# A change to a kernel

A Trainium2 kernel in raw Bass. Each change is traced through the code before it is run; then its result is given, and at the end why.

## The inputs

From the reference program:

~~~python
kernel_name = 'mk_early_fusion_d1_tok_img768_r4_edd465'
~~~

The reference program's inputs, by name, type and shape:

~~~text
x: float32 [32, 112, 112, 3]
txt: float32 [32, 32, 192]
L0_tok_gamma: float32 [3840]
L0_tok_beta: float32 [3840]
L0_tok_W: float32 [3840, 192]
L0_tok_b: float32 [192]
L0_attn_w_qkv: float32 [576, 192]
L0_attn_w_proj: float32 [192, 192]
L0_attn_b_proj: float32 [192]
L0_ffn_ln1_g: float32 [192]
L0_ffn_ln1_b: float32 [192]
L0_ffn_qkv_w: float32 [576, 192]
L0_ffn_proj_w: float32 [192, 192]
L0_ffn_proj_b: float32 [192]
L0_ffn_ln2_g: float32 [192]
L0_ffn_ln2_b: float32 [192]
L0_ffn_gate_w: float32 [8, 192]
L0_ffn_gate_b: float32 [8]
L0_ffn_w1: float32 [8, 768, 192]
L0_ffn_b1: float32 [8, 768]
L0_ffn_w2: float32 [8, 192, 768]
L0_ffn_b2: float32 [8, 192]
~~~

## The kernel

This version passes the check below. Parts that the changes do not touch are left out, as marked.

~~~python
from contextlib import ExitStack
import concourse.bass as bass
from concourse import mybir
ALU = mybir.AluOpType
ACT = mybir.ActivationFunctionType
AX = mybir.AxisListType
F32 = mybir.dt.float32
U32 = mybir.dt.uint32
I32 = mybir.dt.int32
IMAGES = 32
SIDE = 7
PATCHES = SIDE * SIDE
TEXT = 32
SEQ = PATCHES + TEXT
DIM = 192
# ... lines 16 to 31 left out
PAIR = 2 * PATCHES
PAIRS = IMAGES // 2
BN = 6
EXPERTS = 8
TOP = 2
HIDDEN = 768
HIDDEN_CHUNKS = HIDDEN // 128
TOKENS = IMAGES * SEQ
TILE = 128
REGION = TOKENS + TILE
TILES = (TOP * TOKENS + EXPERTS * (TILE - 1)) // TILE
ROW = DIM + 2
NOWHERE = 1 << 20
LOGIT_AT, RANK_AT = 200, 216
# ... lines 46 to 49 left out
COMBINE = 8
def build(nc, t):
    with ExitStack() as ctx:
        def sb(name, shape, dt=F32):
            return ctx.enter_context(nc.sbuf_tensor(name, shape, dt))
        def sem(name):
            return ctx.enter_context(nc.semaphore(name))
        stream = sb("stream", [SEQ, IMAGES, DIM])
        ident = sb("ident", [128, 128])
        ones = sb("ones", [128, 128])
# ... lines 60 to 65 stand in the diff
        w_halo = sb("w_halo", [KC, FEATURE_CHUNKS - CENTER_CHUNKS, DIM])
        gain = sb("gain", [KC, SHIFTS * CENTER_CHUNKS + 2])
        shift = sb("shift", [KC, SHIFTS * CENTER_CHUNKS + 2])
        w_scaled = arena_b[0:KC, :].rearrange("k (s c d) -> k s c d", s=SHIFTS, c=CENTER_CHUNKS)
# ... lines 70 to 81 left out
        mv_k = sb("mv_k", [PAIR, 2, 3, 2])
        mv = sb("mv", [PAIR, PAIRS, 3, 2])
        stat = sb("stat", [PAIR, 8, PAIRS])
        raw = sb("raw", [PAIR, PAIRS, DIM])
# ... lines 86 to 88 left out
        k_one = sb("k_one", [128, 1])
        bn_x = sb("bn_x", [SEQ, 2, BN])
        mv_x = sb("mv_x", [SEQ, 2, 2])
        veps = sb("veps", [SEQ, 2, 1])
# ... lines 93 to 98 stand in the diff
        v1 = sb("v1", [SEQ, 2, HEADS, HEAD + 1])
        mpad = sb("mpad", [SEQ, 2, GROUPS, ROWS, SLOT])
        qm = sb("qm", [128, 2, GROUPS, SEQ])
        probs = sb("probs", [SEQ, 2, ROWS, GROUPS, SEQ])
# ... lines 103 to 105 left out
        inner = sb("inner", [SEQ, IMAGES, DIM])
        affine = sb("affine", [KC, 2, 2, CHUNKS])
        w_gate = sb("w_gate", [KC + 1, CHUNKS, EXPERTS])
        bn_t = sb("bn_t", [SEQ, 2, BN])
# ... lines 110 to 115 stand in the diff
        before = sb("before", [SEQ, SEQ])
        iota = sb("iota", [SEQ, TOP, EXPERTS])
        region = sb("region", [SEQ, EXPERTS])
        logit = sb("logit", [SEQ, 2, EXPERTS])
        best = sb("best", [SEQ, 2, 8])
        best_at = sb("best_at", [SEQ, 2, 8], U32)
        chosen = sb("chosen", [SEQ, 2, TOP])
        mask = sb("mask", [SEQ, 2, TOP, EXPERTS])
        hits = sb("hits", [SEQ, 2, EXPERTS])
        seen = sb("seen", [SEQ, 2, EXPERTS])
        gap = sb("gap", [SEQ, 2, 1])
        egap = sb("egap", [SEQ, 2, 1])
        esum = sb("esum", [SEQ, 2, 1])
        place = sb("place", [SEQ, 2, EXPERTS])
        placed = sb("placed", [SEQ, 2, TOP, EXPERTS])
        slot_f = sb("slot_f", [SEQ, 2, TOP])
        slot = sb("slot", [SEQ, 2, TOP], U32)
        dest = sb("dest", [SEQ, TOP])
        rows = sb("rows", [SEQ, 2, TOP, ROW])
        padding = sb("padding", [TILE, ROW])
        cnt = sb("cnt", [1, EXPERTS])
        cnt_i = sb("cnt_i", [1, EXPERTS], I32)
        need = sb("need", [1, EXPERTS])
        need_i = sb("need_i", [1, EXPERTS], I32)
        upto = sb("upto", [1, 2, EXPERTS])
        jota = sb("jota", [1, TILES])
        past = sb("past", [1, TILES, EXPERTS])
# ... lines 143 to 158 left out
        got = arena_a[0:SEQ, 0:2 * TOP * COMBINE * DIM].rearrange("s (p k b d) -> s p k b d", p=2, k=TOP, b=COMBINE)
        ps_s = ctx.enter_context(nc.psum_tensor("ps_s", [128, ROWS, 512], F32))
        ps_q = ctx.enter_context(nc.psum_tensor("ps_q", [128, 512], F32))
        ps_a = ctx.enter_context(nc.psum_tensor("ps_a", [128, 512], F32))
# ... lines 163 to 165 left out
        ident_zero = sem("ident_zero")
# ... lines 167 to 183 left out
        dve_step = sem("dve_step")
# ... lines 185 to 187 left out
        emb_moved = [sem(f"emb_moved{p}") for p in range(2)]
        stats_ready = sem("stats_ready")
        pool_step = sem("pool_step")
        norm_ready = sem("norm_ready")
        xn_ready = sem("xn_ready")
# ... lines 193 to 208 left out
        pr_ps = sem("pr_ps")
        res_done = sem("res_done")
        stored = sem("stored")
        bn_done = sem("bn_done")
        rec_done = sem("rec_done")
        route_in = sem("route_in")
# ... lines 215 to 221 stand in the diff
        logit_ps = sem("logit_ps")
        rank_ps = sem("rank_ps")
        logit_read = sem("logit_read")
        rank_read = sem("rank_read")
        route_step = sem("route_step")
        gap_ready = sem("gap_ready")
        egap_ready = sem("egap_ready")
        hits_ready = sem("hits_ready")
        rows_filled = sem("rows_filled")
        slots_ready = sem("slots_ready")
        place_step = sem("place_step")
        slot_step = sem("slot_step")
        att_done = sem("att_done")
        scattered = [sem(f"scattered{p}") for p in range(2)]
# ... lines 236 to 241 left out
        pT_ps = sem("pT_ps")
        pT_ready = sem("pT_ready")
        h_ps = sem("h_ps")
        h_ready = sem("h_ready")
# ... lines 246 to 251 stand in the diff
        summing = sem("summing")
        out_done = sem("out_done")
        block = ctx.enter_context(nc.Block())
        def pipeline(eng, step, lags):
            first, last = lags + lags % 2, IMAGES - 2
            for n in range(first):
                step(n, n % 2, n)
            with eng.Fori(first // 2, last // 2) as pair:
                step(pair * 2, 0, None)
                step(pair * 2 + 1, 1, None)
            for n in range(last, IMAGES + lags):
                step(n, n % 2, n)
        def runs(known, lag):
# ... lines 265 to 272 stand in the diff
            sp.dma_start(shift[:, :], t["shift"]).then_inc(small_in, 16)
            sp.dma_start(b_row[:, :], t["tok_b"]).then_inc(small_in, 16)
            sp.dma_start(w_halo[:, :, :], t["w_halo"]).then_inc(w_in, 16)
            sp.dma_start(w_center[:, :, :, :], t["w_center"]).then_inc(w_in, 16)
            def load(k, p, known):
                if known is None or known >= 2:
                    sp.wait_ge(pix_used, k - 1)
                    sp.wait_ge(emb_ps, k - 1)
                sp.dma_start(pix[:, p, :], t["pix"][k]).then_inc(pix_in[p], 16)
                sp.dma_start(pixT[:, p, :, :], t["pixT"][k]).then_inc(pixT_in[p], 16)
            for name, tile in (("affine", affine), ("gate", w_gate), ("before", before), ("iota", iota),
                               ("region", region), ("dest", dest), ("padding", padding), ("jota", jota)):
                sp.dma_start(tile[:], t[name]).then_inc(route_in, 16)
            for k in range(2):
                load(k, k, k)
            with sp.Fori(1, PAIRS // 2) as pair:
                k = pair * 2
# ... lines 290 to 297 stand in the diff
                                 raw[half_ * PATCHES:(half_ + 1) * PATCHES, k, :]).then_inc(emb_moved[p], 16)
            for k in range(2):
                move(k, k, k)
            with sp.Fori(1, PAIRS // 2) as pair:
                k = pair * 2
                move(k, 0, None)
                move(k + 1, 1, None)
            sp.wait_ge(tables, 3)
            sp.wait_ge(route_in, 16 * ROUTE_LOADS)
            for e in range(EXPERTS):
                count = sp.value_load(cnt_i[0:1, e:e + 1], min_val=0, max_val=TOKENS)
                sp.dma_start(t["routed"][bass.ds(count + e * REGION, TILE), :], padding[:, :]).then_inc(padded, 16)
            sp.dma_start(t["routed"][EXPERTS * REGION:EXPERTS * REGION + TILE, :], padding[:, :]).then_inc(padded, 16)
            sp.wait_ge(padded, 16 * (EXPERTS + 1))
            for p in range(2):
                sp.wait_ge(scattered[p], 16 * TOP * IMAGES // 2)
            def fetch(j, p, known):
# ... lines 315 to 326 stand in the diff
            for j in range(2):
                fetch(j, j, j)
            with sp.Fori(1, TILES // 2) as pair:
                fetch(pair * 2, 0, None)
                fetch(pair * 2 + 1, 1, None)
            for p in range(2):
                sp.wait_ge(ys_out[p], 16 * TILES // 2)
            for c in range(IMAGES // COMBINE):
                if c >= 2:
                    sp.wait_ge(summed, c - 1)
                for k in range(TOP):
                    sp.dma_start(got[:, c % 2, k], t["results"][k * TOKENS:(k + 1) * TOKENS, :]
                                 .rearrange("(b s) d -> s b d", s=SEQ)[:, c * COMBINE:(c + 1) * COMBINE, :])\
                        .then_inc(got_in[c % 2], 16)
            for c in range(IMAGES // COMBINE):
                sp.wait_ge(summed, c + 1)
                sp.dma_start(t["out"][c * COMBINE:(c + 1) * COMBINE].rearrange("b s d -> s b d"),
                             stream[:, c * COMBINE:(c + 1) * COMBINE, :]).then_inc(out_done, 16)
            sp.wait_ge(out_done, 16 * (IMAGES // COMBINE))
        @block.gpsimd
        def _(pool):
# ... lines 348 to 353 stand in the diff
            nc.gpsimd.affine_select(out=ident[:, :], in_=ident[:, :], compare_op=ALU.not_equal, fill=1.0,
                                    base=0, pattern=[[-1, 128]], channel_multiplier=1).then_inc(consts, 1)
            nc.gpsimd.memset(k_one[:, :], 0.0).then_inc(mpad_zero, 1)
# ... lines 357 to 367 left out
            nc.gpsimd.tensor_tensor(w_fold[:, CENTER_CHUNKS:, :], w_halo[:, :, :],
                                    gain[:, n:n + 2].unsqueeze(2).to_broadcast([KC, 2, DIM]), ALU.mult)\
                .then_inc(scaled_pool, 1)
            for s in (3, 4):
                nc.gpsimd.tensor_tensor(w_scaled[:, s], w_center[:, s],
                                        gain[:, s * CENTER_CHUNKS:(s + 1) * CENTER_CHUNKS].unsqueeze(2)
                                        .to_broadcast([KC, CENTER_CHUNKS, DIM]), ALU.mult).then_inc(scaled_pool, 1)
            pool.wait_ge(scaled_pool, 3)
            nc.gpsimd.tensor_tensor(w_scaled[:, 3], w_scaled[:, 3], w_scaled[:, 4], ALU.add).then_inc(scaled_pool, 1)
            pool.wait_ge(var_ready, 1)
# ... lines 378 to 386 stand in the diff
                    nonlocal steps
# ... lines 388 to 394 stand in the diff
                then(tt(veps[:, p], mv_x[:, p, 1:2], eps[0:SEQ, :], ALU.add))
                then(tt(rstd[:, p], veps[:, p], half[0:SEQ, 0:1], ALU.pow))
                then(tt(veps[:, p], mv_x[:, p, 0:1], rstd[:, p], ALU.mult))
                last = tt(nmr[:, p], veps[:, p], minus_one[0:SEQ, :], ALU.mult)
                if block:
                    then(last)
# ... lines 401 to 407 stand in the diff
            with pool.Fori(1, IMAGES // 2) as pair:
# ... lines 409 to 445 stand in the diff
                    in_=ys[:, p, :], in_offset=None, bounds_check=TOP * TOKENS - 1, oob_is_err=False)\
                    .then_inc(ys_out[p], 16)
            with pool.Fori(0, TILES // 2) as pair:
                send(pair * 2, 0)
                send(pair * 2 + 1, 1)
        @block.scalar
        def _(act):
            act.dma_start(stream[PATCHES:SEQ, :, :], t["txt"]).then_inc(text_in, 16)
# ... lines 454 to 462 left out
            def stage(k, p):
                act.wait_ge(emb_ps, k + 1)
                nc.scalar.copy(raw[:, k, :], (ps_q, ps_a)[p][0:PAIR, 0:DIM]).then_inc(emb_raw, 1)
            with act.Fori(0, PAIRS // 2) as pair:
                k = pair * 2
# ... lines 468 to 470 left out
            def normalize(block, i, p):
                act.wait_ge(norm_ready, i + block * IMAGES + 1)
                if block == 0:
                    nc.scalar.activation(xn[:, p], stream[:, i, :], ACT.Identity,
# ... lines 475 to 483 stand in the diff
                    act.wait_ge(aT_ps, n + base + 1)
                    src = ps_a[0:KC, 0:CHUNKS * SEQ].rearrange("k (c s) -> k c s", c=CHUNKS)
                    if block == 0:
                        nc.scalar.copy(aT[:, p], src).then_inc(aT_ready, 1)
                    else:
                        for c in range(CHUNKS):
                            last = nc.scalar.activation(aT[:, p, c], src[:, c], ACT.Identity,
                                                        bias=affine[:, 0, 1, c:c + 1], scale=affine[:, 0, 0, c:c + 1])
                        last.then_inc(aT_ready, 1)
                if runs(known, 1):
                    act.wait_ge(st_ps, n + base)
                    nc.scalar.activation(probs[:, 1 - p], ps_s[0:SEQ, :, 0:GROUPS * SEQ]
                                         .rearrange("k r (g q) -> k r g q", g=GROUPS),
                                         ACT.Exp, scale=HEAD ** -0.5).then_inc(p_ready, 1)
                if runs(known, 2):
# ... lines 499 to 501 left out
                if block and runs(known, 4):
                    act.wait_ge(gap_ready, n - 3)
                    nc.scalar.activation(egap[:, p], gap[:, p], ACT.Exp).then_inc(egap_ready, 1)
                if runs(known, 0):
                    act.wait_ge(qk_ps, n + base + 1)
                    nc.scalar.activation(qk[:, p], ps_q[:, 0:2 * GROUPS * SEQ]
                                         .rearrange("k (a g s) -> k a g s", a=2, g=GROUPS),
                                         ACT.Identity, bias=k_one[:, :]).then_inc(qk_ready, 1)
                if runs(known, -1):
                    normalize(block, n + 1, 1 - p)
                if block and runs(known, 3):
                    act.wait_ge(tT_ps, n - 2)
                    src = ps_a[0:KC, 0:CHUNKS * SEQ].rearrange("k (c s) -> k c s", c=CHUNKS)
                    for c in range(CHUNKS):
                        last = nc.scalar.activation(tT[0:KC, c], src[:, c], ACT.Identity,
                                                    bias=affine[:, 1, 1, c:c + 1], scale=affine[:, 1, 0, c:c + 1])
                    last.then_inc(tT_ready, 1)
                if block and runs(known, 4):
# ... lines 520 to 525 stand in the diff
                    last.then_inc(rows_filled, 1)
                if block and runs(known, 2):
# ... lines 528 to 534 stand in the diff
                pipeline(act, lambda n, p, known: step(b, n, p, known), lag_of(b))
            def expert(j, p):
                act.wait_ge(pT_ps, j + 1)
                for c in range(CHUNKS):
                    last = nc.scalar.activation(pT[0:KC, p, c], ps_a[0:KC, c * TILE:(c + 1) * TILE], ACT.Identity,
                                                bias=affine[:, 1, 1, c:c + 1], scale=affine[:, 1, 0, c:c + 1])
# ... lines 541 to 545 left out
            with act.Fori(0, TILES // 2) as pair:
                expert(pair * 2, 0)
                expert(pair * 2 + 1, 1)
        @block.vector
        def _(dve):
            steps = [0]
            def then(instruction):
                instruction.then_inc(dve_step, 1)
                steps[0] += 1
                dve.wait_ge(dve_step, steps[0])
# ... lines 556 to 559 left out
            for s in range(3):
                then(nc.vector.tensor_tensor(w_scaled[:, s], w_center[:, s],
                                             gain[:, s * CENTER_CHUNKS:(s + 1) * CENTER_CHUNKS].unsqueeze(2)
                                             .to_broadcast([KC, CENTER_CHUNKS, DIM]), ALU.mult))
                if s:
                    then(nc.vector.tensor_tensor(w_scaled[:, 0], w_scaled[:, 0], w_scaled[:, s], ALU.add))
# ... lines 566 to 572 stand in the diff
                for h in range(2):
                    nc.vector.bn_stats(bn_c[:, p, h * BN:(h + 1) * BN], tile[:, h * CENTER // 2:(h + 1) * CENTER // 2])\
                        .then_inc(dve_step, 1)
                nc.vector.bn_stats(bn_h[:, p, :], tile[:, CENTER:FEATURES]).then_inc(dve_step, 1)
                nc.vector.bn_stats(bn_e[:, p, 0:BN], own[:, 0:PATCH:PATCH - 1, :]).then_inc(dve_step, 1)
                nc.vector.bn_stats(bn_e[:, p, BN:2 * BN], own.rearrange("t r (w c) -> t r w c", c=CHANNELS)
# ... lines 579 to 597 stand in the diff
            d_h, d_e, d, nmean, var = (stat[:, j, :] for j in range(5))
            share = HALO / COPIED
            then(nc.vector.tensor_tensor(d_h, m_h, m_c, ALU.subtract))
            then(nc.vector.tensor_tensor(d_e, m_e, m_c, ALU.subtract))
            then(nc.vector.tensor_tensor(d, m_h, m_e, ALU.subtract))
            then(nc.vector.scalar_tensor_tensor(out=nmean, in0=d, scalar=-share, in1=m_c,
                                                op0=ALU.mult, op1=ALU.subtract))
            then(nc.vector.tensor_tensor(d_h, d_h, d_h, ALU.mult))
            then(nc.vector.tensor_tensor(d_e, d_e, d_e, ALU.mult))
            then(nc.vector.tensor_tensor(d_h, d_h, v_h, ALU.add))
            then(nc.vector.tensor_tensor(d_e, d_e, v_e, ALU.add))
            then(nc.vector.tensor_tensor(d_h, d_h, d_e, ALU.subtract))
            then(nc.vector.scalar_tensor_tensor(out=var, in0=d_h, scalar=share, in1=v_c, op0=ALU.mult, op1=ALU.add))
            then(nc.vector.tensor_scalar(d, d, share, None, ALU.mult))
            then(nc.vector.tensor_tensor(d, d, d, ALU.mult))
            then(nc.vector.tensor_tensor(var, var, d, ALU.subtract))
            nc.vector.tensor_scalar(stat[:, 6, :], var, 1e-3, None, ALU.add).then_inc(var_ready, 1)
            dve.wait_ge(rstd_ready, 1)
            dve.wait_ge(sums_out, 2)
            def finish(k):
                dve.wait_ge(emb_raw, k + 1)
                nc.vector.scalar_tensor_tensor(out=raw[:, k, :], in0=colsum[:, :], scalar=stat[:, 3:4, k],
                                               in1=raw[:, k, :], op0=ALU.mult, op1=ALU.add).then_inc(dve_step, 1)
                dve.wait_ge(dve_step, k + 1 + steps[0])
                nc.vector.scalar_tensor_tensor(out=raw[:, k, :], in0=raw[:, k, :], scalar=stat[:, 7:8, k],
                                               in1=bias_all[:, :], op0=ALU.mult, op1=ALU.add).then_inc(emb_done, 1)
            with dve.Fori(0, PAIRS // 2) as pair:
                k = pair * 2
# ... lines 626 to 651 stand in the diff
                nc.vector.tensor_tensor(mask[:, p], iota[:, :, :], chosen[:, p].unsqueeze(2)
# ... lines 653 to 663 stand in the diff
                                        .to_broadcast([SEQ, TOP, EXPERTS]), ALU.mult).then_inc(place_step, 1)
                dve.wait_ge(egap_ready, i + 1)
                nc.vector.tensor_scalar(esum[:, p], egap[:, p], 1.0, None, ALU.add).then_inc(place_step, 1)
                dve.wait_ge(place_step, 4 * i + 1)
                nc.vector.tensor_reduce(slot_f[:, p], placed[:, p], AX.X, ALU.add).then_inc(place_step, 1)
                if known is None or known >= 2:
                    dve.wait_ge(scattered[p], 16 * (i - p))
                dve.wait_ge(place_step, 4 * i + 2)
                nc.vector.reciprocal(rows[:, p, 0, DIM:DIM + 1], esum[:, p]).then_inc(place_step, 1)
                dve.wait_ge(place_step, 4 * i + 4)
                nc.vector.tensor_tensor(rows[:, p, 1, DIM:DIM + 1], rows[:, p, 0, DIM:DIM + 1], egap[:, p], ALU.mult)\
                    .then_inc(slot_step, 1)
                nc.vector.tensor_copy(rows[:, p, :, DIM + 1].bitcast(U32), dest[:, :]).then_inc(slot_step, 1)
                nc.vector.tensor_copy(slot[:, p], slot_f[:, p]).then_inc(slot_step, 1)
                dve.wait_ge(slot_step, 3 * i + 3)
                nc.vector.tensor_scalar(dest[:, :], dest[:, :], float(SEQ), None, ALU.add).then_inc(slots_ready, 1)
            nc.vector.memset(pT[KC:KC + 1, :, :, :], 1.0).then_inc(consts, 1)
            dve.wait_ge(emb_moved[0], 16 * PAIRS)
            dve.wait_ge(emb_moved[1], 16 * PAIRS)
# ... lines 683 to 685 left out
            dve.wait_ge(route_in, 16 * ROUTE_LOADS)
            def step(block, n, p, known):
                base = block * IMAGES
                if runs(known, 0):
# ... lines 690 to 719 stand in the diff
                    nc.vector.reciprocal(rec[:, 1 - p], av[:, :, HEAD:HEAD + 1]).then_inc(rec_done, 1)
                    dve.wait_ge(rec_done, n + base)
                    nc.vector.tensor_tensor(o[:, 1 - p], av[:, :, 0:HEAD],
# ... lines 723 to 737 stand in the diff
                count[0] += 1
                instruction.then_inc(table_step, 1)
                dve.wait_ge(table_step, count[0])
            dve.wait_ge(total_ps, 1)
            then(nc.vector.tensor_copy(cnt[:, :], ps_v[0:1, 0:EXPERTS]))
            nc.vector.tensor_copy(cnt_i[:, :], cnt[:, :]).then_inc(tables, 1)
            then(nc.vector.tensor_scalar(need[:, :], cnt[:, :], float(TILE - 1), None, ALU.add))
# ... lines 745 to 749 left out
            for d in (1, 2, 4):
                then(nc.vector.tensor_copy(upto[:, b, 0:d], upto[:, a, 0:d]))
                then(nc.vector.tensor_tensor(upto[:, b, d:], upto[:, a, d:], upto[:, a, 0:EXPERTS - d], ALU.add))
                a, b = b, a
            wide = [1, TILES, EXPERTS]
            then(nc.vector.tensor_tensor(past[:, :, :], upto[:, a].unsqueeze(1).to_broadcast(wide),
                                         jota[:, :].unsqueeze(2).to_broadcast(wide), ALU.is_le))
            then(nc.vector.tensor_reduce(tile_e[:, :], past[:, :, :], AX.X, ALU.add))
            then(nc.vector.tensor_tensor(past[:, :, :], past[:, :, :], need[:, :].unsqueeze(1).to_broadcast(wide),
                                         ALU.mult))
            then(nc.vector.tensor_reduce(tile_s[:, :], past[:, :, :], AX.X, ALU.add))
            then(nc.vector.tensor_tensor(tile_l[:, :], jota[:, :], tile_s[:, :], ALU.subtract))
            then(nc.vector.tensor_scalar(tile_s[:, :], tile_e[:, :], float(EXPERTS), float(TILE), ALU.is_lt, ALU.mult))
            then(nc.vector.tensor_tensor(tile_l[:, :], tile_l[:, :], tile_s[:, :], ALU.mult))
            then(nc.vector.tensor_scalar(tile_s[:, :], tile_e[:, :], float(REGION), None, ALU.mult))
            then(nc.vector.tensor_tensor(tile_l[:, :], tile_l[:, :], tile_s[:, :], ALU.add))
            nc.vector.tensor_copy(row_i[:, :], tile_l[:, :]).then_inc(tables, 1)
            then(nc.vector.tensor_scalar(tile_e[:, :], tile_e[:, :], float(EXPERTS - 1), None, ALU.min))
            nc.vector.tensor_copy(expert_i[:, :], tile_e[:, :]).then_inc(tables, 1)
            def scale(j, p, known):
                dve.wait_ge(y_ps, j + 1)
                dve.wait_ge(expert_in[p], 24 * (j - p) + 48)
                dve.wait_ge(picked_in[p], 8 * (j - p) + 16)
                nc.vector.tensor_tensor(y[:, p], (ps_q, ps_o)[p][:, 0:DIM], eb[:, p], ALU.add).then_inc(y_added, 1)
                dve.wait_ge(y_added, j + 1)
                if known is None or known >= 2:
                    dve.wait_ge(ys_out[p], 8 * (j - p))
                nc.vector.tensor_scalar(ys[:, p], y[:, p], picked[:, p, DIM:DIM + 1], None, ALU.mult)\
                    .then_inc(ys_ready, 1)
            for j in range(2):
                scale(j, j, j)
            with dve.Fori(1, TILES // 2) as pair:
                scale(pair * 2, 0, None)
                scale(pair * 2 + 1, 1, None)
            dve.wait_ge(res_done, IMAGES)
            for c in range(IMAGES // COMBINE):
                dve.wait_ge(got_in[c % 2], 32 * (c // 2 + 1))
                to = stream[:, c * COMBINE:(c + 1) * COMBINE, :]
                nc.vector.tensor_tensor(to, to, got[:, c % 2, 0], ALU.add).then_inc(summing, 1)
                dve.wait_ge(summing, c + 1)
                nc.vector.tensor_tensor(to, to, got[:, c % 2, 1], ALU.add).then_inc(summed, 1)
        @block.tensor
        def _(pe):
# ... lines 793 to 803 left out
            pe.matmul(row, ones[0:1, 0:1], b_row[:, :], start=False, stop=True).then_inc(bias_ps, 1)
            pe.wait_ge(folded, 1)
            for c in range(FEATURE_CHUNKS):
                pe.matmul(ps_v[0:PAIR, 0:DIM], ones[0:KC, 0:PAIR], w_fold[:, c, :],
                          start=(c == 0), stop=(c == FEATURE_CHUNKS - 1))
            pe.wait_ge(bias_out, 1)
            pe.matmul(ps_v[0:PAIR, DIM:2 * DIM], ones[0:1, 0:PAIR], bias_row[:, :], start=True, stop=True)\
                .then_inc(sums_ps, 1)
            def embed(k, p, known):
                pe.wait_ge(pixT_in[p], 8 * (k - p) + 16)
                if known is None or known >= 2:
                    pe.wait_ge(emb_raw, k - 1)
                for c in range(FEATURE_CHUNKS):
                    last = pe.matmul((ps_q, ps_a)[p][0:PAIR, 0:DIM], pixT[:, p, c, :], w_fold[:, c, :],
# ... lines 818 to 821 left out
            with pe.Fori(1, PAIRS // 2) as pair:
                k = pair * 2
# ... lines 824 to 826 left out
            pe.wait_ge(emb_raw, PAIRS)
# ... lines 828 to 833 left out
            def step(block, n, p, known):
                base = block * IMAGES
                q = 1 - p
                if runs(known, 0):
                    pe.wait_ge(xn_ready, n + base + 1)
                    if known is None or known + base >= 1:
                        pe.wait_ge(aT_ready, n + base)
                    if block and (known is None or known >= 4):
                        pe.wait_ge(logit_read, n - 3)
                    if block and (known is None or known >= 5):
                        pe.wait_ge(rank_read, 2 * (n - 4))
                    for c in range(CHUNKS):
                        last = pe.transpose(ps_a[0:KC, c * SEQ:(c + 1) * SEQ], xn[:, p, c * KC:(c + 1) * KC],
# ... lines 847 to 855 left out
                if runs(known, 2):
                    pe.wait_ge(o_ready, n + base - 1)
                    if known is None or known + base >= 3:
                        pe.wait_ge(att_done, n + base - 2)
# ... lines 860 to 881 left out
                if runs(known, 2):
# ... lines 883 to 887 left out
                    last.then_inc(pr_ps, 1)
# ... lines 889 to 897 left out
                if block and runs(known, 3):
                    pe.wait_ge(xh_ready, n - 2)
                    if known is not None and known >= IMAGES:
                        if known - 4 < IMAGES:
                            pe.wait_ge(logit_read, n - 3)
                        if known - 5 < IMAGES:
                            pe.wait_ge(rank_read, 2 * (n - 4))
# ... lines 905 to 908 left out
                for j, (g, r) in enumerate(heads()):
# ... lines 910 to 918 left out
                    if j == 0:
                        pe.wait_ge(p_ready, n + base)
                        pe.wait_ge(v_ready, n + base)
                        if known is not None and known >= IMAGES:
                            pe.wait_ge(qk_ready, base + IMAGES)
# ... lines 924 to 928 left out
                if block and runs(known, 3):
# ... lines 930 to 934 left out
                    last.then_inc(logit_ps, 1)
                if block and runs(known, 4):
                    i = n - 4
                    if known is not None and known - 3 >= IMAGES:
                        pe.wait_ge(logit_read, IMAGES)
                        pe.wait_ge(rank_read, 2 * i)
                    pe.wait_ge(hits_ready, i + 1)
                    if known is None or known >= 5:
                        pe.wait_ge(rank_read, 2 * i)
                    rank = ps_a[0:SEQ, RANK_AT:RANK_AT + EXPERTS]
                    pe.matmul(rank, before[:, :], hits[:, p], start=True, stop=False)
                    pe.matmul(rank, ones[0:SEQ, 0:SEQ], seen[:, p], start=False, stop=True).then_inc(rank_ps, 1)
# ... lines 947 to 950 left out
            pe.wait_ge(rank_read, 2 * IMAGES)
            pe.matmul(ps_v[0:1, 0:EXPERTS], ones[0:SEQ, 0:1], seen[:, 0], start=True, stop=True).then_inc(total_ps, 1)
            def rows_in(j, p, known):
# ... lines 954 to 959 left out
                last.then_inc(pT_ps, 1)
# ... lines 961 to 972 left out
            def down(j, p, known):
# ... lines 974 to 979 left out
                last.then_inc(y_ps, 1)
# ... lines 981 to 992 left out
def _inputs(inputs):
# ... lines 994 to 1000 left out
    rows = {}
# ... lines 1002 to 1064 left out
def kernel(**inputs):
# ... lines 1066 to 1069 left out
    tensors = {name: nc.dram_tensor("in_" + name, a.shape, mybir.dt.from_np(a.dtype), kind="ExternalInput").ap()
               for name, a in arrays.items()}
    tensors["out"] = nc.dram_tensor("out", (IMAGES, SEQ, DIM), F32, kind="ExternalOutput").ap()
    tensors["routed"] = nc.dram_tensor("routed", (EXPERTS * REGION + TILE, ROW), F32, kind="Internal").ap()
    tensors["results"] = nc.dram_tensor("results", (TOP * TOKENS, DIM), F32, kind="Internal").ap()
# ... lines 1075 to 1077 left out
~~~

## The check

Each version is built for the chip and then run in the instruction-level simulator with its race detector on. The run must end, and the outputs must be finite and agree with the reference within bounds. A version can fail by a data race, a semaphore race, a deadlock, NaN or inf, wrong values, a read of memory that it has not written, or a refusal by the build. The simulator fills memory that was never written with NaN and refuses most reads of bytes that still belong to an earlier tile. The race detector takes semaphore waits and drains, with what follows from them, as order. Queue order serves between TensorE's matmuls and transposes, except in the row-tile case below; on another engine it does not order a compute instruction's write after an earlier compute instruction's read, whatever the distance. It also counts as data races, when nothing orders them, two engines on one PSUM bank and 32-partition quadrant, reads included; two matmuls from different row tiles of one tiling mode into one bank and quadrant; and two Pool instructions in which different Q7 cores both read or both write the same 16 partitions, the cores being counted from each operand's start partition. A wait on an engine's compute instruction covers its earlier compute instructions. Most reads of SBUF or PSUM bytes last written under another tensor's name are refused, padding included.

## Change 1, to the kernel above

~~~diff
--- before.py
+++ after.py
@@ -60,6 +60,7 @@
         half = sb("half", [128, PAIRS])
         minus_one = sb("minus_one", [128, 1])
         eps = sb("eps", [128, 1])
+        tick = sb("tick", [1, 1])
         arena_a = sb("arena_a", [128, SHIFTS * CENTER_CHUNKS * DIM])
         arena_b = sb("arena_b", [128, SHIFTS * CENTER_CHUNKS * DIM])
         w_center = arena_a[0:KC, :].rearrange("k (s c d) -> k s c d", s=SHIFTS, c=CENTER_CHUNKS)
@@ -93,6 +94,8 @@
         rstd = sb("rstd", [SEQ, 2, 1])
         rstd2 = sb("rstd2", [SEQ, 2, 1])
         nmr = sb("nmr", [SEQ, 2, 1])
+        scale2 = sb("scale2", [SEQ, 2, 1])
+        nmr2 = sb("nmr2", [SEQ, 2, 1])
         xn = sb("xn", [SEQ, 2, DIM])
         aT = sb("aT", [KC, 2, CHUNKS, SEQ])
         qk = sb("qk", [128, 2, 2, GROUPS, SEQ])
@@ -110,6 +113,9 @@
         mv_t = sb("mv_t", [SEQ, 2, 2])
         rstd_t = sb("rstd_t", [SEQ, IMAGES, 1])
         nmr_t = sb("nmr_t", [SEQ, IMAGES, 1])
+        rstd_s = sb("rstd_s", [SEQ, 2, 1])
+        mr_s = sb("mr_s", [SEQ, 2, 1])
+        nmr_s = sb("nmr_s", [SEQ, 2, 1])
         veps_t = sb("veps_t", [SEQ, 2, 1])
         xh = sb("xh", [SEQ, 2, DIM])
         tT = sb("tT", [KC + 1, CHUNKS, SEQ])
@@ -215,7 +221,7 @@
         bn_t_done = sem("bn_t_done")
         stats_t = sem("stats_t")
         root_t = sem("root_t")
-        inner_ready = sem("inner_ready")
+        kept = sem("kept")
         xh_ready = sem("xh_ready")
         tT_ps = sem("tT_ps")
         tT_ready = sem("tT_ready")
@@ -246,6 +252,7 @@
         y_ps = sem("y_ps")
         y_added = sem("y_added")
         ys_ready = sem("ys_ready")
+        ticked = sem("ticked")
         ys_out = [sem(f"ys_out{p}") for p in range(2)]
         got_in = [sem(f"got_in{p}") for p in range(2)]
         summed = sem("summed")
@@ -265,8 +272,6 @@
             return known is None or 0 <= known - lag < IMAGES
         def lag_of(block):
             return (2, 5)[block]
-        def apart(eng):
-            eng.wait_ge(ident_zero, 1)
         @block.sync
         def _(sp):
             sp.dma_start(gain[:, :], t["gain"]).then_inc(small_in, 16)
@@ -290,8 +295,6 @@
                 load(k, 0, None)
                 load(k + 1, 1, None)
             def move(k, p, known):
-                if known is None or known >= 2:
-                    sp.wait_ge(emb_moved[p], 16 * (k - p))
                 sp.wait_ge(emb_done, k + 1)
                 for half_ in range(2):
                     sp.dma_start(stream[0:PATCHES, 2 * k + half_, :],
@@ -315,12 +318,8 @@
                 row = sp.value_load(row_i[0:1, bass.ds(j, 1)], min_val=0, max_val=EXPERTS * REGION)
                 expert = sp.value_load(expert_i[0:1, bass.ds(j, 1)], min_val=0, max_val=EXPERTS - 1)
                 if known is None or known >= 2:
-                    sp.wait_ge(pT_ps, j - 1)
-                    sp.wait_ge(ys_ready, j - 1)
                     sp.wait_ge(ys_out[p], 8 * (j - p))
                 sp.dma_start(picked[:, p, :], t["routed"][bass.ds(row, TILE), :]).then_inc(picked_in[p], 16)
-                if known is None or known >= 2:
-                    sp.wait_ge(y_ps, j - 1)
                 sp.dma_start(e1[:, p], t["e1"][expert]).then_inc(expert_in[p], 16)
                 sp.dma_start(e2[:, p], t["e2"][expert]).then_inc(expert_in[p], 16)
                 sp.dma_start(eb[:, p], t["eb"][expert].to_broadcast([TILE, DIM])).then_inc(expert_in[p], 16)
@@ -348,6 +347,7 @@
             nc.gpsimd.memset(ident[:, :], 0.0).then_inc(ident_zero, 1)
             nc.gpsimd.memset(ones[:, :], 1.0).then_inc(consts, 1)
             nc.gpsimd.memset(half[:, :], -0.5).then_inc(consts, 1)
+            nc.gpsimd.memset(tick[:, :], 0.0).then_inc(ticked, 1)
             nc.gpsimd.memset(minus_one[:, :], -1.0).then_inc(consts, 1)
             nc.gpsimd.memset(eps[:, :], EPS).then_inc(consts, 1)
             pool.wait_ge(ident_zero, 1)
@@ -378,9 +378,10 @@
             nc.gpsimd.tensor_tensor(stat[:, 7, :], stat[:, 6, :], half[0:PAIR, :], ALU.pow).then_inc(rstd_ready, 1)
             nc.gpsimd.memset(seen[:, :, :], 0.0).then_inc(consts, 1)
             pool_incs = [0]
+            tt = nc.gpsimd.tensor_tensor
             def norm(block, i, p, known):
                 base = block * IMAGES
-                per = (3, 7)[block]
+                per = (3, 8)[block]
                 at = pool_incs[0] + i * per
                 steps = 0
                 def then(instruction):
@@ -388,7 +389,6 @@
                     steps += 1
                     instruction.then_inc(pool_step, 1)
                     pool.wait_ge(pool_step, at + steps)
-                tt = nc.gpsimd.tensor_tensor
                 if known is None or known + base >= 2:
                     pool.wait_ge(xn_ready, i + base - 1)
                 pool.wait_ge(stats_ready, i + base + 1)
@@ -401,7 +401,9 @@
                     then(tt(veps[:, p], mv_x[:, p, 1:2], rstd[:, p], ALU.mult))
                     then(tt(veps[:, p], veps[:, p], rstd[:, p], ALU.mult))
                     then(tt(veps[:, p], veps[:, p], eps[0:SEQ, :], ALU.add))
-                    last = tt(rstd2[:, p], veps[:, p], half[0:SEQ, 0:1], ALU.pow)
+                    then(tt(rstd2[:, p], veps[:, p], half[0:SEQ, 0:1], ALU.pow))
+                    tt(scale2[:, p], rstd[:, p], rstd2[:, p], ALU.mult)
+                    last = tt(nmr2[:, p], nmr[:, p], rstd2[:, p], ALU.mult)
                 last.then_inc(norm_ready, 1)
             for i in range(2):
                 norm(0, i, i, i)
@@ -409,37 +411,40 @@
                 norm(0, pair * 2, 0, None)
                 norm(0, pair * 2 + 1, 1, None)
             pool_incs[0] += 3 * IMAGES
-            def finish_block(i, p):
-                tt = nc.gpsimd.tensor_tensor
+            def root(i, p):
                 pool.wait_ge(stats_t, i + 1)
                 tt(veps_t[:, p], mv_t[:, p, 1:2], eps[0:SEQ, :], ALU.add).then_inc(root_t, 1)
                 pool.wait_ge(root_t, 4 * i + 1)
-                tt(rstd_t[:, i], veps_t[:, p], half[0:SEQ, 0:1], ALU.pow).then_inc(root_t, 1)
+                tt(rstd_s[:, p], veps_t[:, p], half[0:SEQ, 0:1], ALU.pow).then_inc(root_t, 1)
                 pool.wait_ge(root_t, 4 * i + 2)
-                tt(veps_t[:, p], mv_t[:, p, 0:1], rstd_t[:, i], ALU.mult).then_inc(root_t, 1)
+                tt(mr_s[:, p], mv_t[:, p, 0:1], rstd_s[:, p], ALU.mult).then_inc(root_t, 1)
                 pool.wait_ge(root_t, 4 * i + 3)
-                tt(nmr_t[:, i], veps_t[:, p], minus_one[0:SEQ, :], ALU.mult).then_inc(root_t, 1)
+            def keep(i, p):
+                tt(nmr_t[:, i], mr_s[:, p], minus_one[0:SEQ, :], ALU.mult)
+                tt(rstd_t[:, i], rstd_s[:, p], ones[0:SEQ, 0:1], ALU.mult).then_inc(kept, 1)
                 tt(stream[:, i, :], stream[:, i, :], inner[:, i, :], ALU.add).then_inc(res_done, 1)
-            def scatter(i, p):
-                pool.wait_ge(slots_ready, i + 1)
-                pool.wait_ge(rows_filled, i + 1)
-                apart(pool)
-                for k in range(TOP):
-                    nc.gpsimd.indirect_dma_start(
-                        out=t["routed"], out_offset=bass.IndirectOffsetOnAxis(ap=slot[:, p, k:k + 1], axis=0),
-                        in_=rows[:, p, k, :], in_offset=None).then_inc(scattered[p], 16)
             norm(1, 0, 0, 0)
             def step(n, p, known):
                 if runs(known, -1):
                     norm(1, n + 1, 1 - p, None if known is None else known + 1)
                 if runs(known, 2):
-                    finish_block(n - 2, p)
+                    root(n - 2, p)
                 if runs(known, 5):
-                    scatter(n - 5, 1 - p)
+                    pool.wait_ge(slots_ready, n - 4)
+                    pool.wait_ge(rows_filled, n - 4)
+                if runs(known, 2):
+                    tt(nmr_s[:, p], mr_s[:, p], minus_one[0:SEQ, :], ALU.mult).then_inc(root_t, 1)
+                    keep(n - 2, p)
+                if runs(known, 5):
+                    for k in range(TOP):
+                        nc.gpsimd.indirect_dma_start(
+                            out=t["routed"], out_offset=bass.IndirectOffsetOnAxis(ap=slot[:, 1 - p, k:k + 1], axis=0),
+                            in_=rows[:, 1 - p, k, :], in_offset=None).then_inc(scattered[1 - p], 16)
             pipeline(pool, step, 5)
             def send(j, p):
                 pool.wait_ge(ys_ready, j + 1)
-                apart(pool)
+                pool.wait_ge(ticked, j + 1)
+                tt(tick[:, :], minus_one[0:1, :], eps[0:1, :], ALU.mult).then_inc(ticked, 1)
                 nc.gpsimd.indirect_dma_start(
                     out=t["results"],
                     out_offset=bass.IndirectOffsetOnAxis(ap=picked[:, p, DIM + 1:DIM + 2].bitcast(U32), axis=0),
@@ -475,9 +480,9 @@
                                          bias=nmr[:, p], scale=rstd[:, p]).then_inc(xn_ready, 1)
                     return
                 nc.scalar.activation(inner[:, i, :], stream[:, i, :], ACT.Identity,
-                                     bias=nmr[:, p], scale=rstd[:, p]).then_inc(inner_ready, 1)
-                act.wait_ge(inner_ready, i + 1)
-                nc.scalar.activation(xn[:, p], inner[:, i, :], ACT.Copy, scale=rstd2[:, p]).then_inc(xn_ready, 1)
+                                     bias=nmr[:, p], scale=rstd[:, p])
+                nc.scalar.activation(xn[:, p], stream[:, i, :], ACT.Identity,
+                                     bias=nmr2[:, p], scale=scale2[:, p]).then_inc(xn_ready, 1)
             def step(block, n, p, known):
                 base = block * IMAGES
                 if runs(known, 0):
@@ -520,6 +525,7 @@
                     i = n - 4
                     if known is None or known >= 6:
                         act.wait_ge(scattered[p], 16 * (i - p))
+                    act.wait_ge(kept, i + 1)
                     for k in range(TOP):
                         last = nc.scalar.activation(rows[:, p, k, 0:DIM], inner[:, i, :], ACT.Identity,
                                                     bias=nmr_t[:, i], scale=rstd_t[:, i])
@@ -528,7 +534,7 @@
                     i = n - 2
                     act.wait_ge(root_t, 4 * i + 4)
                     nc.scalar.activation(xh[:, p], inner[:, i, :], ACT.Identity,
-                                         bias=nmr_t[:, i], scale=rstd_t[:, i]).then_inc(xh_ready, 1)
+                                         bias=nmr_s[:, p], scale=rstd_s[:, p]).then_inc(xh_ready, 1)
             act.wait_ge(route_in, 16 * ROUTE_LOADS)
             for b in range(BLOCKS):
                 normalize(b, 0, 0)
@@ -566,7 +572,7 @@
             dve.wait_ge(scaled_pool, 4)
             nc.vector.tensor_tensor(w_fold[:, 0:CENTER_CHUNKS], w_scaled[:, 0], w_scaled[:, 3], ALU.add)\
                 .then_inc(folded, 1)
-            def statistics(k, p, base):
+            def statistics(k, p, base, known):
                 dve.wait_ge(pix_in[p], 8 * (k - p) + 16)
                 tile = pix[:, p, :]
                 own = tile[:, 0:CENTER].rearrange("t (r c) -> t r c", r=PATCH)
@@ -579,19 +585,21 @@
                                    [:, :, 0:PATCH:PATCH - 1, :]).then_inc(pix_used, 1)
                 dve.wait_ge(dve_step, base + 4)
                 dve.wait_ge(pix_used, k + 1)
-                apart(dve)
+                if known is None or known >= 1:
+                    nc.vector.tensor_copy(mv[:, k - 1], mv_k[:, 1 - p]).then_inc(dve_step, 1)
                 nc.vector.bn_aggr(mv_k[:, p, 0], bn_c[:, p, :]).then_inc(dve_step, 1)
                 nc.vector.bn_aggr(mv_k[:, p, 1], bn_h[:, p, :]).then_inc(dve_step, 1)
                 nc.vector.bn_aggr(mv_k[:, p, 2], bn_e[:, p, :]).then_inc(dve_step, 1)
-                dve.wait_ge(dve_step, base + 7)
-                nc.vector.tensor_copy(mv[:, k], mv_k[:, p]).then_inc(dve_step, 1)
             base = steps[0]
-            with dve.Fori(0, PAIRS // 2) as pair:
+            for k in range(2):
+                statistics(k, k, max(8 * k - 1, 0) + base, k)
+            with dve.Fori(1, PAIRS // 2) as pair:
                 k = pair * 2
-                statistics(k, 0, k * 8 + base)
-                statistics(k + 1, 1, (k + 1) * 8 + base)
-            steps[0] += 8 * PAIRS
+                statistics(k, 0, k * 8 + (base - 1), None)
+                statistics(k + 1, 1, k * 8 + (base + 7), None)
+            steps[0] += 8 * PAIRS - 1
             dve.wait_ge(dve_step, steps[0])
+            then(nc.vector.tensor_copy(mv[:, PAIRS - 1], mv_k[:, 1]))
             m_c, v_c = mv[:, :, 0, 0], mv[:, :, 0, 1]
             m_h, v_h = mv[:, :, 1, 0], mv[:, :, 1, 1]
             m_e, v_e = mv[:, :, 2, 0], mv[:, :, 2, 1]
@@ -626,26 +634,12 @@
                 finish(k)
                 finish(k + 1)
             steps[0] += PAIRS
-            def image_stats(block, i, p, known):
-                base = block * IMAGES
-                if known is None or known + base >= 2:
-                    dve.wait_ge(norm_ready, i + base - 1)
-                    apart(dve)
-                nc.vector.bn_stats(bn_x[:, p, :], stream[:, i, :]).then_inc(bn_done, 1)
-                dve.wait_ge(bn_done, i + base + 1)
-                apart(dve)
-                nc.vector.bn_aggr(mv_x[:, p, :], bn_x[:, p, :]).then_inc(stats_ready, 1)
-            def route(i, p, known):
+            def experts(i, p):
                 base = 4 * i
-                dve.wait_ge(logit_ps, i + 1)
-                nc.vector.tensor_copy(logit[:, p], ps_a[0:SEQ, LOGIT_AT:LOGIT_AT + EXPERTS]).then_inc(logit_read, 1)
-                dve.wait_ge(logit_read, i + 1)
-                apart(dve)
                 nc.vector.max(best[:, p], logit[:, p]).then_inc(route_step, 1)
                 dve.wait_ge(route_step, base + 1)
-                apart(dve)
+                nc.vector.tensor_tensor(gap[:, p], best[:, p, 1:2], best[:, p, 0:1], ALU.subtract).then_inc(gap_ready, 1)
                 nc.vector.max_index(best_at[:, p], best[:, p], logit[:, p]).then_inc(route_step, 1)
-                nc.vector.tensor_tensor(gap[:, p], best[:, p, 1:2], best[:, p, 0:1], ALU.subtract).then_inc(gap_ready, 1)
                 dve.wait_ge(route_step, base + 2)
                 nc.vector.tensor_copy(chosen[:, p], best_at[:, p, 0:TOP]).then_inc(route_step, 1)
                 dve.wait_ge(route_step, base + 3)
@@ -653,11 +647,6 @@
                                         .to_broadcast([SEQ, TOP, EXPERTS]), ALU.is_equal).then_inc(route_step, 1)
                 dve.wait_ge(route_step, base + 4)
                 nc.vector.tensor_tensor(hits[:, p], mask[:, p, 0], mask[:, p, 1], ALU.add).then_inc(hits_ready, 1)
-            def read_rank(i, p):
-                dve.wait_ge(rank_ps, i + 1)
-                nc.vector.tensor_tensor(place[:, p], ps_a[0:SEQ, RANK_AT:RANK_AT + EXPERTS], region[:, :], ALU.add)\
-                    .then_inc(rank_read, 1)
-                nc.vector.tensor_tensor(seen[:, 1 - p], seen[:, p], hits[:, p], ALU.add).then_inc(rank_read, 1)
             def place_rows(i, p, known):
                 dve.wait_ge(rank_read, 2 * i + 2)
                 nc.vector.tensor_tensor(placed[:, p], mask[:, p], place[:, p].unsqueeze(1)
@@ -690,30 +679,36 @@
                     dve.wait_ge(v_ps, n + base + 1)
                     nc.vector.tensor_copy(v1[:, p, :, 0:HEAD], ps_v[0:SEQ, 0:DIM].rearrange("s (h d) -> s h d", h=HEADS))\
                         .then_inc(v_ready, 1)
+                if runs(known, -1) and (known is None or known + base >= 1):
+                    dve.wait_ge(norm_ready, n + base)
                 if runs(known, 2):
-                    i = n - 2
-                    dve.wait_ge(pr_ps, i + base + 1)
-                    to = (stream, inner)[block][:, i, :]
+                    dve.wait_ge(pr_ps, n + base - 1)
+                    to = (stream, inner)[block][:, n - 2, :]
                     nc.vector.tensor_tensor(to, to, ps_o[0:SEQ, 0:DIM], ALU.add).then_inc(att_done, 1)
-                    if block:
-                        dve.wait_ge(att_done, i + base + 1)
-                        apart(dve)
-                        nc.vector.bn_stats(bn_t[:, p, :], inner[:, i, :]).then_inc(bn_t_done, 1)
-                        if known is None or known >= 4:
-                            dve.wait_ge(root_t, 4 * (i - 1))
-                        dve.wait_ge(bn_t_done, i + 1)
-                        apart(dve)
-                        nc.vector.bn_aggr(mv_t[:, p, :], bn_t[:, p, :]).then_inc(stats_t, 1)
                 if runs(known, -1):
-                    image_stats(block, n + 1, 1 - p, None if known is None else known + 1)
+                    nc.vector.bn_stats(bn_x[:, 1 - p, :], stream[:, n + 1, :]).then_inc(bn_done, 1)
+                    dve.wait_ge(bn_done, n + base + 2)
+                if block and runs(known, 2):
+                    dve.wait_ge(att_done, n + base - 1)
                 if runs(known, 0):
                     dve.wait_ge(s_ps, n + base + 1)
                     nc.vector.tensor_reduce(mpad[:, p, :, :, HEAD].rearrange("q g r -> q r g"),
                                             ps_s[0:SEQ, :, 0:GROUPS * SEQ].rearrange("q r (g k) -> q r g k", g=GROUPS),
                                             AX.X, ALU.max, negate=True).then_inc(max_ready, 1)
+                if runs(known, -1):
+                    nc.vector.bn_aggr(mv_x[:, 1 - p, :], bn_x[:, 1 - p, :]).then_inc(stats_ready, 1)
+                if block and runs(known, 2):
+                    i = n - 2
+                    nc.vector.bn_stats(bn_t[:, p, :], inner[:, i, :]).then_inc(bn_t_done, 1)
+                    dve.wait_ge(bn_t_done, i + 1)
+                    if known is None or known >= 4:
+                        dve.wait_ge(kept, i - 1)
+                if runs(known, 0):
                     dve.wait_ge(mT_ps, n + base + 1)
                     nc.vector.tensor_tensor(qm[:, p], ps_v[:, 0:GROUPS * SEQ].rearrange("k (g s) -> k g s", g=GROUPS),
                                             qk[:, p, 0], ALU.add).then_inc(qm_ready, 1)
+                if block and runs(known, 2):
+                    nc.vector.bn_aggr(mv_t[:, p, :], bn_t[:, p, :]).then_inc(stats_t, 1)
                 if runs(known, 1):
                     dve.wait_ge(av_ps, n + base)
                     av = ps_q[0:SEQ, 0:HEADS * (HEAD + 1)].rearrange("s (h d) -> s h d", h=HEADS)
@@ -723,15 +718,30 @@
                                             rec[:, 1 - p].to_broadcast([SEQ, HEADS, HEAD]), ALU.mult)\
                         .then_inc(o_ready, 1)
                 if block and runs(known, 4):
-                    read_rank(n - 4, p)
+                    dve.wait_ge(rank_ps, n - 3)
                 if block and runs(known, 3):
-                    route(n - 3, 1 - p, None if known is None else known - 3)
+                    dve.wait_ge(logit_ps, n - 2)
+                    nc.vector.tensor_copy(logit[:, 1 - p], ps_a[0:SEQ, LOGIT_AT:LOGIT_AT + EXPERTS])\
+                        .then_inc(logit_read, 1)
+                if block and runs(known, 4):
+                    nc.vector.tensor_tensor(place[:, p], ps_a[0:SEQ, RANK_AT:RANK_AT + EXPERTS], region[:, :], ALU.add)\
+                        .then_inc(rank_read, 1)
+                if block and runs(known, 3):
+                    dve.wait_ge(logit_read, n - 2)
+                if block and runs(known, 4):
+                    nc.vector.tensor_tensor(seen[:, 1 - p], seen[:, p], hits[:, p], ALU.add).then_inc(rank_read, 1)
+                if block and runs(known, 3):
+                    experts(n - 3, 1 - p)
                 if block and runs(known, 4):
                     place_rows(n - 4, p, None if known is None else known - 4)
             for b in range(BLOCKS):
+                base = b * IMAGES
                 if b:
-                    dve.wait_ge(att_done, IMAGES)
-                image_stats(b, 0, 0, 0)
+                    dve.wait_ge(att_done, base)
+                    dve.wait_ge(norm_ready, base)
+                nc.vector.bn_stats(bn_x[:, 0, :], stream[:, 0, :]).then_inc(bn_done, 1)
+                dve.wait_ge(bn_done, base + 1)
+                nc.vector.bn_aggr(mv_x[:, 0, :], bn_x[:, 0, :]).then_inc(stats_ready, 1)
                 pipeline(dve, lambda n, p, known: step(b, n, p, known), lag_of(b))
             count = [0]
             def then(instruction):
~~~

### Trace

1. Hunks in order.
   - New SBUF: `tick`, `scale2`, `nmr2`, `rstd_s`, `mr_s`, `nmr_s`, 44 bytes per partition in all.
   - `inner_ready` becomes `kept`, `ticked` is added, `apart` is dropped.
   - SP `move` loses its `emb_moved` wait. `fetch` loses the `pT_ps`, `ys_ready` and `y_ps` waits.
   - Pool: `tick` memset, `norm` with per 8, `root`/`keep` split, scatter waits moved up, a tick multiply in `send`.
   - ACT: `xn` comes straight from `stream`, rows wait on `kept`, `xh` reads `nmr_s`/`rstd_s`.
   - DVE: the `mv` copy lags one pair; image statistics, `bn_t`, logit and rank reads are interleaved.

2. `apart` waited `ident_zero` ≥ 1, met at the start by the first Pool memset. Its consumers keep real waits: `max` after `logit_read`, `bn_aggr` after `bn_done`. Only `ident` data hung on that semaphore, and Pool's own wait before `affine_select` remains.

3. `move`: each k adds 32 to `emb_moved[p]`, and 8 trips give 256. The printed waiter is DVE at `16 * PAIRS` = 256, the full total, so no partial count is read. `raw[:, k]` is not rewritten after `emb_done`. Lines 683 to 685 are left out.

4. `fetch` at j=2 keeps `ys_out[0]` ≥ 16, tile 0 sent. Are the readers of `picked[:,0]`, `e1`, `e2`, `eb` all behind that? Pool issued that DMA after `ys_ready` ≥ 1; DVE produced it after `y_ps` ≥ 1; PE's `down(0)` is fed by h, pT and the transposes of `picked`. At j=47, p=1, the wait is 8·46=368=23·16, tiles 1..45. The chain closes all four buffers.

5. `tick`: the memset gives 1. `send(0)` waits 1 and makes 2, `send(1)` waits 2, `send(47)` waits 48. Each write follows the previous one. Inputs are [1,1] fp32 at partition 0, written by Pool long before; `scaled_pool` ≥ 3 covers earlier Pool instructions, `ones` included.

6. `norm` in block 1: three `then`, `then(last)`, three more, `then(rstd2)` make 8, matching `per`. `at` starts after 3·32=96. `scale2` carries no increment, but `nmr2` behind it raises `norm_ready`. Does i+2 overwrite `scale2[:,p]` too early? `xn_ready` ≥ i+base-1 means image i-2 was normalized. Algebra: (x·rstd+nmr)·rstd2 = x·scale2+nmr2. The two activations no longer depend on each other, so dropping `inner_ready` leaves no read after write; later readers of `inner` come through `xn_ready`.

7. DVE `statistics`: pair 0 makes 4+3=7 steps, later pairs 4+1+3=8. Bases are 0, 7, 15, 23; the loop's `k*8+(base-1)` at k=2 gives 15, and k+1 gives 8k+7=23. The end is 127. Does the copy of `mv_k[:,1-p]` see finished aggregates? The `base+4` wait names a bn_stats issued after them. It also covers the copy of k-1 before `mv_k[:,p]` is rewritten. `mv[:,15]` is copied from `mv_k[:,1]`, restoring 128 for `finish`.

8. Image statistics: step n handles image n+1 after `norm_ready` ≥ n+base, i.e. image n-1, the previous user of slot 1-p. n=0 in block 1 waits 32; n=0 in block 0 needs none. `bn_done` ≥ n+base+2 matches the count. Slot 0 in block 1 waits `norm_ready` ≥ 32, after image 30's user.

9. `bn_t`/`mv_t`: `att_done` ≥ n+base-1 is image n-2's add. `bn_t[:,p]` is rewritten after the `bn_aggr` of step n-2; waiting on this step's later-issued `att_done` covers it. `mv_t[:,p]` waits `kept` ≥ i-1, image i-2, and Pool's reads precede that increment.

10. Pool `root`: 4 increments per image; the waits 4i+1, 4i+2, 4i+3 stand, and `nmr_s` makes 4i+4, which ACT awaits. Can `rstd_s[:,p]` be overwritten at step n while ACT still reads it for `xh` of image n-4 (ACT step n-2)? `root` first waits `stats_t` ≥ n-1. Before that DVE in step n-1 waited `av_ps` ≥ n-1+base, behind PE's `p_ready` ≥ n-1+base, whose exp is in ACT step n-1, after `xh(n-4)`. For n=33, `p_ready` base+32 comes from ACT step 32, after step 31's `xh(29)`. `nmr_s` is later still.
    `mr_s` and `rstd_s` reads in `keep` precede the next step's Pool instruction waited through `root_t`.

11. `kept`: rows for image n-4 wait `kept` ≥ n-3, raised in Pool step n-2 after both `nmr_t` and `rstd_t`. Those have one slot per image, so nothing is overwritten.

12. Does the earlier `slots_ready`/`rows_filled` wait make a cycle? Pool step n needs image n-5: DVE `place_rows` in DVE step n-1 and rows in ACT step n-1. That DVE step needs `egap` from ACT step n-1, scatter of image n-7 (Pool step n-2), and `kept` for image n-5 (Pool step n-3). ACT step n-1 needs `kept` of image n-5 and, for `xh`, Pool step n-1. All point back. Within step n, `stats_ready` for n+1 now follows `s_ps` of n; ACT issues `qk` before `normalize(n+1)`, so that pair is acyclic too. At n=36 the last scatter is image 31.

13. Logit and rank: DVE waits `rank_ps` ≥ n-3, then `logit_ps` ≥ n-2. PE issues logit n-3 before rank n-4 in the same step, and rank needs `hits` from DVE step n-1, so both arrive. Bank `ps_a`: PE's next transposes wait `logit_read` and `rank_read` 2(n-4), stated for their own n. With n=3 only the logit is read, and PE step 4 waits `logit_read` ≥ 1. The last rank at n=35 reads alone.

14. `seen[:,p]` was awaited by `rank_read` 2i+2 in the previous `place_rows`; `hits` comes through `rank_ps`. `gap[:,1-p]` is rewritten after `egap_ready` was awaited for image n-5. `route_step` base+1 to base+4 still match max, max_index, chosen, mask.

15. Semaphores grow by one net. The 44 bytes are small; the space total cannot be formed from the printed lines.

16. No fault stands. The riskiest new access is Pool's write of `rstd_s[:,p]` over ACT's `xh` read; PE's `pe.wait_ge(p_ready, n + base)` ahead of `av_ps` closes it. The remaining doubt is in unprinted PE and DVE lines. The forecast is that the version passes.

Verdict before the run: it passes the check (chance of passing: 86 in 100).

### Result

The version passed the check.

## Why change 1 passed

A near version failed with a data race:

~~~text
PsumBankConflict: PSUM bank conflict (core 0): DVE READ(ps_a) and the earlier PE WRITE(ps_a) both use PSUM bank 5, partitions 0-31, and nothing orders them: the earlier instruction is PE instruction #2375 and engine DVE is only synchronized with PE instructions through #2373.
Prior Instruction I-3607 :  PE Matmult out=[dt.float32@ps_a_set+216:[[512, 81], [1, 8]]] in=[dt.float32@seen_set:[[16, 81], [1, 8]], dt.float32@ones_set:[[128, 81], [1, 81]]] start_tensor_calc=False stop_tensor_calc=True tile_size=(128, 128) tile_position=(0, 0)  update:S[rank_ps]++1
[cut]
~~~

From that version to this one:

~~~diff
--- before.py
+++ after.py
@@ -253,4 +253,5 @@
         y_added = sem("y_added")
         ys_ready = sem("ys_ready")
+        ticked = sem("ticked")
         ys_out = [sem(f"ys_out{p}") for p in range(2)]
         got_in = [sem(f"got_in{p}") for p in range(2)]
@@ -347,4 +348,5 @@
             nc.gpsimd.memset(ones[:, :], 1.0).then_inc(consts, 1)
             nc.gpsimd.memset(half[:, :], -0.5).then_inc(consts, 1)
+            nc.gpsimd.memset(tick[:, :], 0.0).then_inc(ticked, 1)
             nc.gpsimd.memset(minus_one[:, :], -1.0).then_inc(consts, 1)
             nc.gpsimd.memset(eps[:, :], EPS).then_inc(consts, 1)
@@ -442,5 +444,6 @@
             def send(j, p):
                 pool.wait_ge(ys_ready, j + 1)
-                tt(tick[:, :], minus_one[0:1, :], eps[0:1, :], ALU.mult)
+                pool.wait_ge(ticked, j + 1)
+                tt(tick[:, :], minus_one[0:1, :], eps[0:1, :], ALU.mult).then_inc(ticked, 1)
                 nc.gpsimd.indirect_dma_start(
                     out=t["results"],
@@ -715,4 +718,6 @@
                                             rec[:, 1 - p].to_broadcast([SEQ, HEADS, HEAD]), ALU.mult)\
                         .then_inc(o_ready, 1)
+                if block and runs(known, 4):
+                    dve.wait_ge(rank_ps, n - 3)
                 if block and runs(known, 3):
                     dve.wait_ge(logit_ps, n - 2)
@@ -720,5 +725,4 @@
                         .then_inc(logit_read, 1)
                 if block and runs(known, 4):
-                    dve.wait_ge(rank_ps, n - 3)
                     nc.vector.tensor_tensor(place[:, p], ps_a[0:SEQ, RANK_AT:RANK_AT + EXPERTS], region[:, :], ALU.add)\
                         .then_inc(rank_read, 1)
~~~

The tightest place is PSUM `ps_a`, where PE writes the logit columns at 200 and then the rank columns at 216, both in one bank. In block 1 step n, PE raises `logit_ps` for image n-3 and then writes rank for image n-4 before `rank_ps`. DVE now waits `dve.wait_ge(rank_ps, n - 3)` and then `logit_ps` before `nc.vector.tensor_copy(logit[:, 1 - p], ...)`, so both PE writes are behind its first read.

In the near version the `rank_ps` wait stood after that copy. The message fits: a DVE read of `ps_a` meets a PE matmul into `ps_a_set+216` that updates `rank_ps`, with DVE synchronized only through #2373 while the write is #2375. The message does not print the DVE read in full, but the block 1 step reads `ps_a` on DVE only in the logit copy and in the `place` add, and in the near version the add already stood behind `rank_ps`, so the read is the logit copy. Disjoint columns do not help: the check and the Trainium skill's PSUM page both count bank and 32-partition quadrant.

The early wait makes no cycle, since rank needs `hits` from DVE's previous step. PE's next transposes wait on `logit_read` and `rank_read`, and step 3 has no rank write. In `send`, `ticked` orders successive writes of `tick`; that this alone would have failed is not run.

On a chip. No chip run of this version is shown, and a pass in the simulator leaves that open.

The trace in hindsight. The forecast was right. Step 13 is nearest to the deciding place: it has the two waits, PE's order (logit n-3, then rank n-4) and the proof against deadlock. It does not say that waiting `rank_ps` first keeps PE's rank write off DVE's logit read in the same bank, so that risk was closed only in part. Step 16 named `rstd_s` as riskiest; that chain recounts correctly. Steps 4 and 10 rest partly on left-out PE lines. The pass settles for the checker the doubts on left-out lines in steps 3 and 16 and the space in step 15.

To carry over. When reads of two results in one PSUM bank are interleaved on DVE, check that the first read waits for every PE write to that bank and quadrant that PE may issue before it is held back, even when the columns differ; then check that the earlier wait makes no cycle.
